# Tridiagonalisation loop of the eigensolver: rescheduling the Vector engine's work around the reflector request to the Tensor engine

A Trainium2 kernel in raw Bass, reviewed for correctness before it was run.

## The reference

~~~python
import numpy as np
import jax
import jax.numpy as jnp
def _softmax(x, axis=-1):
    return jax.nn.softmax(x, axis=axis)
def _gelu(x):
    return jax.nn.gelu(x, approximate=True)
def _silu(x):
    return jax.nn.silu(x)
def _sigmoid(x):
    return jax.nn.sigmoid(x)
def _layernorm(x, axis=-1, eps=1e-05):
    m = jnp.mean(x, axis=axis, keepdims=True)
    v = jnp.var(x, axis=axis, keepdims=True)
    return (x - m) / jnp.sqrt(v + eps)
def _scatter_add(tgt, idx, src, axis=0):
    return tgt.at[idx].add(src)
def _segment_sum(src, seg, n):
    return jax.ops.segment_sum(src, seg, n)
kernel_name = 'mk_adj_ffn_d2_adj_r2_ccca41'
def setup_inputs(seed: int=0):
    np.random.seed(seed)
    _w = jnp.asarray
    def _rec_inputs():
        import jax
        import jax.numpy as jnp
        _gk = jax.random.key(seed)
        x = -0.000125 + 0.9999 * jax.random.normal(jax.random.fold_in(_gk, 1), (128, 64, 128), jnp.float32)
        _a = jax.random.bernoulli(jax.random.fold_in(_gk, 2), 0.125, (64, 64))
        _a = jnp.logical_or(_a, jnp.swapaxes(_a, -1, -2))
        _a = jnp.logical_or(_a, jnp.eye(64, dtype=bool))
        _af = _a.astype(jnp.float32)
        _af = _af * jax.random.uniform(jax.random.fold_in(_gk, 3), (64, 64), jnp.float32, 0.05, 0.000488281)
        adj = _af
        return (x, adj)
    x, adj = _rec_inputs()
    def _L0_gnn_setup():
        import jax, jax.numpy as jnp
        import numpy as np
        B, T, D, H = (64, 1024, 128, 128)
        MAX_SKIP = 4
        def _lstm_last(Wih, Whh, bih, bhh, xs):
            N, _, Hd = xs.shape
            bias = bih + bhh
            def step(carry, x_t):
                h, c = carry
                g = x_t @ Wih.T + h @ Whh.T + bias
                i, f, gg, o = jnp.split(g, 4, axis=-1)
                c = jax.nn.sigmoid(f) * c + jax.nn.sigmoid(i) * jnp.tanh(gg)
                h = jax.nn.sigmoid(o) * jnp.tanh(c)
                return ((h, c), None)
            init = (jnp.zeros((N, Hd), xs.dtype), jnp.zeros((N, Hd), xs.dtype))
            (h_last, _), _ = jax.lax.scan(step, init, jnp.swapaxes(xs, 0, 1))
            return h_last
        key = jax.random.key(seed)
        ks = jax.random.split(key, 8)
        s = 0.05
        x = jax.random.normal(ks[0], (B, T, D), jnp.float32)
        adj = jax.random.uniform(ks[1], (T, T), jnp.float32) / T
        Wg0 = jax.random.normal(ks[2], (D, H), jnp.float32) * s
        bg0 = jnp.zeros((H,), jnp.float32)
        Wg1 = jax.random.normal(ks[3], (H, H), jnp.float32) * s
        bg1 = jnp.zeros((H,), jnp.float32)
        Wih = jax.random.normal(ks[4], (MAX_SKIP, 4 * H, H), jnp.float32) * s
        Whh = jax.random.normal(ks[5], (MAX_SKIP, 4 * H, H), jnp.float32) * s
        bih = jax.random.normal(ks[6], (MAX_SKIP, 4 * H), jnp.float32) * s
        bhh = jax.random.normal(ks[7], (MAX_SKIP, 4 * H), jnp.float32) * s
        return dict(x=x, adj=adj, Wg0=Wg0, bg0=bg0, Wg1=Wg1, bg1=bg1, Wih=Wih, Whh=Whh, bih=bih, bhh=bhh)
    _L0_gnn_all = _L0_gnn_setup()
    _L0_gnn_in = {k: v for k, v in _L0_gnn_all.items() if k in ('Wg0', 'bg0', 'Wg1', 'bg1', 'Wih', 'Whh', 'bih', 'bhh')}
    del _L0_gnn_all
    def _L0_ffn_setup():
        import jax, jax.numpy as jnp
        import numpy as np
        B, K, D = (256, 16, 128)
        E = 32
        H = int(D * 0.25)
        key = jax.random.key(seed)
        ks = jax.random.split(key, 7)
        d_rs = D ** (-0.5)
        h_rs = H ** (-0.5)
        x = jax.random.normal(ks[0], (B, K, D), dtype=jnp.float32)
        router_w = jax.random.uniform(ks[1], (E, D), jnp.float32, -d_rs, d_rs)
        router_b = jax.random.uniform(ks[2], (E,), jnp.float32, -d_rs, d_rs)
        W1 = jax.random.uniform(ks[3], (E, D, H), jnp.float32, -h_rs, h_rs)
        b1 = jax.random.uniform(ks[4], (E, H), jnp.float32, -h_rs, h_rs)
        W2 = jax.random.uniform(ks[5], (E, H, D), jnp.float32, -d_rs, d_rs)
        b2 = jax.random.uniform(ks[6], (E, D), jnp.float32, -d_rs, d_rs)
        return {'x': x, 'router_w': router_w, 'router_b': router_b, 'W1': W1, 'b1': b1, 'W2': W2, 'b2': b2}
    _L0_ffn_all = _L0_ffn_setup()
    _L0_ffn_in = {k: v for k, v in _L0_ffn_all.items() if k in ('router_w', 'router_b', 'W1', 'b1', 'W2', 'b2')}
    del _L0_ffn_all
    def _L1_gnn_setup():
        import jax, jax.numpy as jnp
        import numpy as np
        B, N, D_IN, HID, D_OUT = (64, 512, 128, 128, 128)
        key = jax.random.key(seed)
        kf, ka, kw1, kw2 = jax.random.split(key, 4)
        features = jax.random.normal(kf, (B, N, D_IN), dtype=jnp.float32)
        A = jax.random.uniform(ka, (N, N), dtype=jnp.float32)
        A = 0.5 * (A + A.T)
        lim1 = float(np.sqrt(6.0 / (D_IN + HID)))
        lim2 = float(np.sqrt(6.0 / (HID + D_OUT)))
        W1 = jax.random.uniform(kw1, (D_IN, HID), minval=-lim1, maxval=lim1, dtype=jnp.float32)
        b1 = jnp.zeros((HID,), jnp.float32)
        W2 = jax.random.uniform(kw2, (HID, D_OUT), minval=-lim2, maxval=lim2, dtype=jnp.float32)
        b2 = jnp.zeros((D_OUT,), jnp.float32)
        return {'features': features, 'A': A, 'W1': W1, 'b1': b1, 'W2': W2, 'b2': b2}
    _L1_gnn_all = _L1_gnn_setup()
    _L1_gnn_in = {k: v for k, v in _L1_gnn_all.items() if k in ('W1', 'b1', 'W2', 'b2')}
    del _L1_gnn_all
    def _L1_ffn_setup():
        import jax, jax.numpy as jnp
        import numpy as np
        TOP_K = 2
        key = jax.random.key(seed)
        ks = jax.random.split(key, 4)
        B, L, D, H, E = (8, 2048, 128, 512, 8)
        s = 0.02
        return {'x': jax.random.normal(ks[0], (B, L, D), jnp.float32), 'Wg': jax.random.normal(ks[1], (D, E), jnp.float32) * s, 'bg': jnp.zeros((E,), jnp.float32), 'W1': jax.random.normal(ks[2], (E, D, H), jnp.float32) * s, 'b1': jnp.zeros((E, H), jnp.float32), 'W2': jax.random.normal(ks[3], (E, H, D), jnp.float32) * s, 'b2': jnp.zeros((E, D), jnp.float32)}
    _L1_ffn_all = _L1_ffn_setup()
    _L1_ffn_in = {k: v for k, v in _L1_ffn_all.items() if k in ('Wg', 'bg', 'W1', 'b1', 'W2', 'b2')}
    del _L1_ffn_all
    return {'x': x, 'adj': adj, 'L0_gnn_Wg0': _L0_gnn_in['Wg0'], 'L0_gnn_bg0': _L0_gnn_in['bg0'], 'L0_gnn_Wg1': _L0_gnn_in['Wg1'], 'L0_gnn_bg1': _L0_gnn_in['bg1'], 'L0_gnn_Wih': _L0_gnn_in['Wih'], 'L0_gnn_Whh': _L0_gnn_in['Whh'], 'L0_gnn_bih': _L0_gnn_in['bih'], 'L0_gnn_bhh': _L0_gnn_in['bhh'], 'L0_ffn_router_w': _L0_ffn_in['router_w'], 'L0_ffn_router_b': _L0_ffn_in['router_b'], 'L0_ffn_W1': _L0_ffn_in['W1'], 'L0_ffn_b1': _L0_ffn_in['b1'], 'L0_ffn_W2': _L0_ffn_in['W2'], 'L0_ffn_b2': _L0_ffn_in['b2'], 'L1_gnn_W1': _L1_gnn_in['W1'], 'L1_gnn_b1': _L1_gnn_in['b1'], 'L1_gnn_W2': _L1_gnn_in['W2'], 'L1_gnn_b2': _L1_gnn_in['b2'], 'L1_ffn_Wg': _L1_ffn_in['Wg'], 'L1_ffn_bg': _L1_ffn_in['bg'], 'L1_ffn_W1': _L1_ffn_in['W1'], 'L1_ffn_b1': _L1_ffn_in['b1'], 'L1_ffn_W2': _L1_ffn_in['W2'], 'L1_ffn_b2': _L1_ffn_in['b2']}
def reference(x, adj, L0_gnn_Wg0, L0_gnn_bg0, L0_gnn_Wg1, L0_gnn_bg1, L0_gnn_Wih, L0_gnn_Whh, L0_gnn_bih, L0_gnn_bhh, L0_ffn_router_w, L0_ffn_router_b, L0_ffn_W1, L0_ffn_b1, L0_ffn_W2, L0_ffn_b2, L1_gnn_W1, L1_gnn_b1, L1_gnn_W2, L1_gnn_b2, L1_ffn_Wg, L1_ffn_bg, L1_ffn_W1, L1_ffn_b1, L1_ffn_W2, L1_ffn_b2):
    import jax
    import jax.numpy as jnp
    def _L0_gnn_ref(x, adj, Wg0, bg0, Wg1, bg1, Wih, Whh, bih, bhh):
        import jax, jax.numpy as jnp
        import numpy as np
        B, T, D, H = (64, 1024, 128, 128)
        MAX_SKIP = 4
        def _lstm_last(Wih, Whh, bih, bhh, xs):
            N, _, Hd = xs.shape
            bias = bih + bhh
            def step(carry, x_t):
                h, c = carry
                g = x_t @ Wih.T + h @ Whh.T + bias
                i, f, gg, o = jnp.split(g, 4, axis=-1)
                c = jax.nn.sigmoid(f) * c + jax.nn.sigmoid(i) * jnp.tanh(gg)
                h = jax.nn.sigmoid(o) * jnp.tanh(c)
                return ((h, c), None)
            init = (jnp.zeros((N, Hd), xs.dtype), jnp.zeros((N, Hd), xs.dtype))
            (h_last, _), _ = jax.lax.scan(step, init, jnp.swapaxes(xs, 0, 1))
            return h_last
        h = jax.nn.relu(jnp.einsum('ts,bsh->bth', adj, x @ Wg0 + bg0))
        h = jax.nn.relu(jnp.einsum('ts,bsh->bth', adj, h @ Wg1 + bg1))
        Bv, Tv, Hd = h.shape
        for p in range(1, MAX_SKIP + 1):
            nw = Tv // p
            wins = h[:, :nw * p, :].reshape(Bv * nw, p, Hd)
            last = _lstm_last(Wih[p - 1], Whh[p - 1], bih[p - 1], bhh[p - 1], wins)
            idx = jnp.arange(nw) * p + (p - 1)
            h = h.at[:, idx, :].set(last.reshape(Bv, nw, Hd))
        return h
    def _L0_ffn_ref(x, router_w, router_b, W1, b1, W2, b2):
        import jax, jax.numpy as jnp
        import numpy as np
        B, K, D = (256, 16, 128)
        E = 32
        H = int(D * 0.25)
        xf = x.reshape(-1, D)
        logits = xf @ router_w.T + router_b
        idx = jnp.argmax(logits, axis=-1)
        w1t = jnp.take(W1, idx, axis=0)
        h = jnp.einsum('nd,ndh->nh', xf, w1t) + jnp.take(b1, idx, axis=0)
        h = jax.nn.relu(h)
        w2t = jnp.take(W2, idx, axis=0)
        out = jnp.einsum('nh,nhd->nd', h, w2t) + jnp.take(b2, idx, axis=0)
        out = jax.nn.relu(out)
        return out.reshape(x.shape)
    def _L1_gnn_ref(features, A, W1, b1, W2, b2):
        import jax, jax.numpy as jnp
        import numpy as np
        B, N, D_IN, HID, D_OUT = (64, 512, 128, 128, 128)
        deg = jnp.sum(A, axis=0) + jnp.sum(A, axis=1) - jnp.diagonal(A)
        d_inv_sqrt = jnp.where(deg > 0, jax.lax.rsqrt(deg), 0.0)
        L = jnp.diag(deg) - A
        L_norm = d_inv_sqrt[:, None] * L * d_inv_sqrt[None, :]
        _, U = jnp.linalg.eigh(L_norm)
        agg = jnp.einsum('mn,bnd->bmd', U.T, features)
        h = jax.nn.relu(agg @ W1 + b1)
        out = h @ W2 + b2
        return jnp.einsum('nm,bmd->bnd', U, out)
    def _L1_ffn_ref(x, Wg, bg, W1, b1, W2, b2):
        import jax, jax.numpy as jnp
        import numpy as np
        TOP_K = 2
        B, L, D = x.shape
        E = W1.shape[0]
        xf = x.reshape(-1, D)
        gate_logits = xf @ Wg + bg
        top_w, top_i = jax.lax.top_k(gate_logits, TOP_K)
        top_w = jax.nn.softmax(top_w, axis=-1)
        w_dense = jnp.sum(jax.nn.one_hot(top_i, E, dtype=xf.dtype) * top_w[..., None], axis=1)
        out = jnp.zeros_like(xf)
        for e in range(E):
            h = jax.nn.gelu(xf @ W1[e] + b1[e], approximate=False)
            out = out + w_dense[:, e:e + 1] * (h @ W2[e] + b2[e])
        return out.reshape(B, L, D)
    x = x + _L0_gnn_ref(_layernorm(x, axis=-1), adj, L0_gnn_Wg0, L0_gnn_bg0, L0_gnn_Wg1, L0_gnn_bg1, L0_gnn_Wih, L0_gnn_Whh, L0_gnn_bih, L0_gnn_bhh)
    x = x + _L0_ffn_ref(_layernorm(x, axis=-1), L0_ffn_router_w, L0_ffn_router_b, L0_ffn_W1, L0_ffn_b1, L0_ffn_W2, L0_ffn_b2)
    x = x + _L1_gnn_ref(_layernorm(x, axis=-1), adj, L1_gnn_W1, L1_gnn_b1, L1_gnn_W2, L1_gnn_b2)
    x = x + _L1_ffn_ref(_layernorm(x, axis=-1), L1_ffn_Wg, L1_ffn_bg, L1_ffn_W1, L1_ffn_b1, L1_ffn_W2, L1_ffn_b2)
    return x
_drawn_inputs = setup_inputs
def setup_inputs(seed=0):
    import zlib
    import numpy as np
    out = dict(_drawn_inputs(seed))
    spreads = {'L0_gnn_bg0': (0.0, 0.8),
     'L0_gnn_bg1': (0.0, 0.748),
     'L1_gnn_b1': (0.0, 0.1),
     'L1_gnn_b2': (0.0, 0.1),
     'L1_ffn_bg': (0.0, 0.1),
     'L1_ffn_b1': (0.0, 0.568),
     'L1_ffn_b2': (0.0, 0.1)}
    factors = {'L0_gnn_Wg0': 8.0,
     'L0_gnn_Wg1': 7.66,
     'L0_gnn_Wih': 3.815,
     'L0_gnn_Whh': 4.927,
     'L0_ffn_b1': 3.698}
    for name, (base, spread) in spreads.items():
        noise = np.random.default_rng([zlib.crc32(name.encode()), seed]).standard_normal(out[name].shape)
        drawn = base * np.exp(spread * noise) if base else spread * noise
        out[name] = jnp.asarray(drawn.astype(out[name].dtype))
    for name, factor in factors.items():
        out[name] = (out[name] * factor).astype(out[name].dtype)
    return out
~~~

## The kernel before

This version passed the check below.

Parts that the change does not touch are left out, as marked.

~~~python
from contextlib import ExitStack
import concourse.bass as bass
from concourse import mybir
F32 = mybir.dt.float32
BF16 = mybir.dt.bfloat16
F32R = mybir.dt.float32r
I32 = mybir.dt.int32
ALU = mybir.AluOpType
ACT = mybir.ActivationFunctionType
AX = mybir.AxisListType
P = 128
D = 128
NODES = 64
BATCH = 128
TOK = BATCH * NODES
TILE = 512
NT = TOK // TILE
RING = 4
LAG = 3
GROUP = 4
SKIPS = 4
AFTER = 3
# ... lines 23 to 26 left out
EPS = 1e-5
SHIFTS = 24
PASSES = 6
PASSES_LSTM = 4
LEAF = 16
SWEEPS_LSTM, SWEEPS_FFN = 6, 5
BIG = 2.0 ** 100
class Chain:
    def __init__(self, engine, sem):
        self.engine, self.sem, self.n = engine, sem, 0
    def made(self, ins):
        self.n += 1
        ins.then_inc(self.sem, 1)
        return self.n
    def wait(self, n):
        self.engine.wait_ge(self.sem, n)
    def __call__(self, ins):
        self.wait(self.made(ins))
    def restart(self):
        self.engine.sem_clear(self.sem)
        self.n = 0
def build(nc, xT, adj, adjT, wg, bg0, bg1, wihT, whhT, bih, bhh, rwT, rb, f0w1, f0b1, f0w2, f0b2,
          g1w, g1b1, g1b2, wgate, bgate, f1w1, f1b1, f1w2, f1b2, outT):
    with ExitStack() as ctx:
        def sb(name, shape, dt=F32):
            return ctx.enter_context(nc.sbuf_tensor(name, shape, dt))
        def sem(name):
            return ctx.enter_context(nc.semaphore(name))
        X = sb("X", [P, TOK])
        with ExitStack() as first:
            Hh, WL, W11, W21, W10, W20 = (first.enter_context(nc.sbuf_tensor(name, shape, F32)) for name, shape in (
# ... lines 58 to 63 left out
        NXH, NXL = sb("NXH", [P, GROUP, TILE], F32R), sb("NXL", [P, GROUP, TILE], F32R)
        HIDH, HIDL = sb("HIDH", [P, RING, TILE], F32R), sb("HIDL", [P, RING, TILE], F32R)
        W21L = sb("W21L", [P, E1, C1, D], F32R)
        WG = sb("WG", [P, 2, D])
        BG = sb("BG", [P, 2, D])
        WIH, WHH = WL[:, 0], WL[:, 1]
        BL = sb("BL", [P, 2, SKIPS, 4])
        RW = sb("RW", [P, E0])
        RB = sb("RB", [P, E0])
# ... lines 73 to 77 left out
        WGATE = sb("WGATE", [P, E1])
        BGATE = sb("BGATE", [P, E1])
# ... lines 80 to 93 left out
        MIX_A = sb("MIX_A", [P, P])
        MIX_U = sb("MIX_U", [P, P])
        MIX_UT = sb("MIX_UT", [P, P])
        CX = sb("CX", [P, GROUP, TILE])
        SQ = sb("SQ", [P, GROUP, TILE])
        RS = sb("RS", [P, GROUP, TILE])
        NX = sb("NX", [P, GROUP, TILE])
        PS = ctx.enter_context(nc.psum_tensor("PS", [P, 8, TILE], F32))
        LG = sb("LG", [P, GROUP * 4, E0])
# ... lines 103 to 105 left out
        RSTD = sb("RSTD", [P, GROUP * 4])
        OHT = RS[0:E0, :, :]
# ... lines 108 to 112 left out
        WB, PR = SQ[:, 0:2, :], SQ[:, 2:4, :]
        BLS = sb("BLS", [P, SKIPS, 4])
        GT = (CX, SQ)
        CC, TC, HS = RS[:, 0:2, :], RS[:, 2:4, :], NX[:, 0:2, :]
# ... lines 117 to 119 left out
        ADJ = sb("ADJ", [NODES, NODES])
        ADJT = sb("ADJT", [NODES, NODES])
        mix_zero = sem("mix_zero")
        WLOADS = [
# ... lines 124 to 130 left out
        GLOADS = [(WG[:, :, :], wg), (BG[:, 0, :], bg0.partition_broadcast(P)), (BG[:, 1, :], bg1.partition_broadcast(P))]
        N_LOADS = len(WLOADS)
        G_LOADS = len(GLOADS) + 2
        AQ = sb("AQ", [NODES, 2 * NODES])
        COL = sb("COL", [NODES, 2])
        RHS = sb("RHS", [NODES, NODES + 1])
        ROWS = sb("ROWS", [NODES, NODES + 1])
        sc = sb("sc", [NODES, 24])
        VC = sb("VC", [NODES, 4])
        ROWT = sb("ROWT", [NODES, 3, NODES])
        NE2 = sb("NE2", [NODES, 2, NODES])
        TMP = sb("TMP", [NODES, 2, NODES])
        SCRATCH = sb("SCRATCH", [NODES, 15 * 3 * NODES])
        XB = SCRATCH[:, 0:NODES * SHIFTS].rearrange("p (i k) -> p i k", k=SHIFTS)
        LAM = sb("LAM", [NODES, SHIFTS])
        REC = sb("REC", [NODES, SHIFTS])
        ZZ = sb("ZZ", [NODES, 2, NODES])
        V6 = sb("V6", [NODES, 3, 2])
        AE = sb("AE", [NODES, 3])
        SC3 = sb("SC3", [NODES, 3, 3])
        lf = sb("lf", [NODES, 42, LEAF + 1])
        UU = sb("UU", [NODES, 2, NODES])
        consts = sem("consts")
        adj_chain = sem("adj_chain")
        eig_v, eig_pe, eig_act, eig_req, eig_sq = (sem(n) for n in
                                                  ("eig_v", "eig_pe", "eig_act", "eig_req", "eig_sq"))
        leaf_v, sturm_v = sem("leaf_v"), sem("sturm_v")
        mixes_ready, rows_read = sem("mixes_ready"), sem("rows_read")
        S = {}
        LN = "mean cent sq var sd rec spread norm "
# ... lines 161 to 166 left out
        L = {(p, n): sem(f"lstm{p}_{n}") for p in range(1, SKIPS + 1) for n in ("gate", "act", "fc", "ig", "c", "tc", "h")}
# ... lines 168 to 182 left out
        GATES = (0, 2, 1, 3)
# ... lines 184 to 197 left out
            sp.wait_ge(mix_zero, 1)
            for r in range(2):
                blk = slice(r * NODES, (r + 1) * NODES)
                sp.dma_start(MIX_A[blk, blk], adjT).then_inc(ld_g, 16)
            for dst, src in WLOADS:
                sp.dma_start(dst, src).then_inc(ld_w, 16)
            sp.wait_ge(mixes_ready, 1)
            for m, (mix, u) in enumerate(((MIX_U, 0), (MIX_UT, 1))):
                for r in range(2):
                    blk = slice(r * NODES, (r + 1) * NODES)
                    sp.dma_start(mix[blk, blk], UU[:, u, :]).then_inc(mixes_ready, 16)
            with sp.Fori(0, NT) as t:
                sp.wait_ge(S["f1", "out"], t + 1)
                sp.dma_start(outT[:, tok(t)], X[:, tok(t)]).then_inc(stored, 16)
            sp.wait_ge(stored, 16 * NT)
        @block.gpsimd
        def _(pool):
            g = nc.gpsimd
            ch = Chain(pool, adj_chain)
            g.memset(ident[:, :], 0.0)
            g.memset(anti[:, :], 0.0)
            g.memset(below[:, :, :], 1.0)
            g.memset(ones[:, :], 1.0)
            g.memset(mean_w[:, :], 1.0 / D)
            g.memset(eps_c[:, 0:1], EPS)
            g.memset(eps_c[:, 1:2], 1e-30)
            ch(g.memset(MIX_A[:, :], 0.0))
            g.affine_select(out=ident[:, :], in_=ident[:, :], compare_op=ALU.not_equal, fill=1.0, base=0,
                            pattern=[[-1, P]], channel_multiplier=1)
            g.affine_select(out=anti[:, :], in_=anti[:, :], compare_op=ALU.not_equal, fill=1.0, base=1,
                            pattern=[[-1, NODES]], channel_multiplier=1)
            ch(g.affine_select(out=below[:, :, :], in_=below[:, :, :], compare_op=ALU.is_gt, fill=0.0, base=0,
                               pattern=[[-1, 2], [-1, NODES]], channel_multiplier=1))
            g.drain().then_inc(consts, 1)
            g.nop().then_inc(mix_zero, 1)
            g.memset(ident_b[:, :], 0.0)
            g.memset(neg_sel[:, :, :], -BIG)
            g.memset(sel1[:, :, :, :], 1.0)
            g.memset(GW3[:, :, :, :], 0.0)
            g.iota(iota_e[:, :], [[1, E0]], base=-64, channel_multiplier=0, allow_small_or_imprecise_dtypes=True)
            g.iota(iota_k[:, :], [[1, SHIFTS]], base=1, channel_multiplier=0, allow_small_or_imprecise_dtypes=True)
            g.iota(iota_p[:, :], [[1, 1]], base=0, channel_multiplier=1, allow_small_or_imprecise_dtypes=True)
            g.memset(MIX_U[:, :], 0.0)
            ch(g.memset(MIX_UT[:, :], 0.0))
            g.affine_select(out=ident_b[:, :], in_=ident_b[:, :], compare_op=ALU.not_equal, fill=1.0, base=0,
                            pattern=[[-1, P]], channel_multiplier=1)
            ch(g.affine_select(out=neg_sel[:, :, :], in_=neg_sel[:, :, :], compare_op=ALU.is_ge, fill=0.0, base=0,
                               pattern=[[P, C0], [1, P]], channel_multiplier=-H0))
            ch(g.affine_select(out=neg_sel[:, :, :], in_=neg_sel[:, :, :], compare_op=ALU.is_gt, fill=0.0, base=H0,
                               pattern=[[-P, C0], [-1, P]], channel_multiplier=H0))
            for u in range(GROUP):
                ch(g.affine_select(out=sel1[:, u, :, :], in_=sel1[:, u, :, :], compare_op=ALU.is_ge, fill=0.0,
                                   base=-32 * u, pattern=[[-3, E1], [0, P]], channel_multiplier=1))
                ch(g.affine_select(out=sel1[:, u, :, :], in_=sel1[:, u, :, :], compare_op=ALU.is_gt, fill=0.0,
                                   base=32 * u + 3, pattern=[[3, E1], [0, P]], channel_multiplier=-1))
            g.drain().then_inc(consts, 1)
            for p in range(1, SKIPS + 1):
                windows, batches, pairs = plan(p)
                cols = windows * batches
                with pool.Fori(0, pairs) as i:
                    for t in range(p):
                        for u in range(2):
                            n = i * (2 * p) + (2 * t + u)
                            gate = lambda k: GT[u][:, k, 0:cols]
                            c, tc = CC[:, u, 0:cols], TC[:, u, 0:cols]
                            if t == 0:
                                pool.wait_ge(L[p, "act"], n + 1)
                                g.tensor_tensor(c, gate(0), gate(2), ALU.mult).then_inc(L[p, "c"], 1)
                            else:
                                pool.wait_ge(L[p, "act"], n + 1)
                                g.tensor_tensor(c, c, gate(1), ALU.mult).then_inc(L[p, "fc"], 1)
                                g.tensor_tensor(gate(0), gate(0), gate(2), ALU.mult).then_inc(L[p, "fc"], 1)
                                pool.wait_ge(L[p, "fc"], i * (4 * (p - 1)) + 4 * (t - 1) + 2 * u + 2)
                                g.tensor_tensor(c, c, gate(0), ALU.add).then_inc(L[p, "c"], 1)
                        for u in range(2):
                            n = i * (2 * p) + (2 * t + u)
                            pool.wait_ge(L[p, "tc"], n + 1)
                            h = window(p, i * 2 + u, p - 1) if t == p - 1 else wide(HS[:, u, :], p)
                            g.tensor_tensor(h, wide(GT[u][:, 3, :], p), wide(TC[:, u, :], p), ALU.mult)\
                             .then_inc(L[p, "h"], 1)
            with pool.Fori(0, NT // GROUP) as i:
                for u in range(GROUP):
                    pool.wait_ge(S["f0", "norm"], i * GROUP + u + 1)
                    g.tensor_copy(Hh[:, tok(i * GROUP + u)], NX[:, u, :]).then_inc(S["f0", "kept"], 1)
            g.nop().then_inc(S["f0", "room"], GROUP)
            with pool.Fori(0, NT // GROUP) as i:
                for u in range(GROUP):
                    t = i * GROUP + u
                    pool.wait_ge(S["f0", "relu"], i * GROUP + u + 1)
                    g.tensor_tensor(X[:, tok(t)], X[:, tok(t)], SQ[:, u, :], ALU.add).then_inc(S["f0", "room"], 1)
            pool.wait_ge(S["f0", "room"], GROUP + NT)
            g.nop().then_inc(S["f0", "out"], 1)
            for k, (w, high, low) in enumerate(((W11[:, :, :], W11H[:, :, :], W11L[:, :, :]),
                                                (W21[:, :, :, :], W21H[:, :, :, :], W21L[:, :, :, :]))):
                g.tensor_copy(high, w).then_inc(S["f1", "split"], 1)
                pool.wait_ge(S["f1", "split"], 2 * k + 1)
                g.tensor_tensor(low, w, high.bitcast(F32), ALU.subtract).then_inc(S["f1", "split"], 1)
        @block.vector
        def _(dve):
            v = nc.vector
            ch = Chain(dve, eig_v)
            dve.wait_ge(consts, 1)
            dve.wait_ge(ld_adj, 32)
            pe_n = [0]
            act_n = [0]
            def ask_pe(ins, step=None):
                pe_n[0] += 1
                ins.then_inc(eig_req, 1)
                if step is not None:
                    gnn_after_reflector(step)
                dve.wait_ge(eig_pe, pe_n[0])
            def root_twice(ins, x, out, tmp, step=None):
                act_n[0] += 1
                ins.then_inc(eig_sq, 1)
                if step is not None:
                    gnn_beside_root(step)
                dve.wait_ge(eig_act, act_n[0])
                ch(v.reciprocal(tmp, out))
                ch(v.scalar_tensor_tensor(out, tmp, x, out, ALU.mult, ALU.add))
            def blocks(x):
                return x.rearrange("p (q d) -> p q d", q=TILE // P)
            def row_bias(row):
                return row.unsqueeze(1).to_broadcast([P, TILE // P, D])
            def done(n, t):
                dve.wait_ge(S["g0", n], t + 1)
            def biased(k, src, bank, dst, t):
                done(src, t)
                v.tensor_tensor(blocks(SQ[:, t % 4, :]), blocks(PS[:, bank, :]), row_bias(BG[:, k, :]), ALU.add)\
                 .then_inc(S["g0", dst], 1)
            def gnn_beside_root(step):
                if step == 0:
                    dve.wait_ge(ld_x, 64)
                    dve.wait_ge(ld_g, 16 * G_LOADS)
                for t in tiles_at(step, 4):
                    biased(0, "y1", 4, "y1s", t)
                for t in tiles_at(step, 6):
                    biased(1, "y2", 6, "y2s", t)
            def gnn_after_reflector(step):
                for t in tiles_at(step, 0):
                    done("mean", t)
                    v.tensor_tensor(CX[:, t % 4, :], X[:, tok(t)], PS[:, 2, :], ALU.subtract).then_inc(S["g0", "cent"], 1)
                for t in tiles_at(step, 2):
                    done("sd", t)
                    cols = slice(4 * (t % 4), 4 * (t % 4) + 4)
                    v.reciprocal(RSTD[:, cols], RSTD[:, cols]).then_inc(S["g0", "rec"], 1)
                for t in tiles_at(step, 3):
                    done("spread", t)
                    v.tensor_tensor(NX[:, t % 4, :], CX[:, t % 4, :], PS[:, 3, :], ALU.mult).then_inc(S["g0", "norm"], 1)
            def s(k):
                return sc[:, k:k + 1]
            def absolute(out, x):
                return v.scalar_tensor_tensor(out, x, -1.0, x, ALU.mult, ALU.max)
            A, QT, I64 = AQ[:, 0:NODES], AQ[:, NODES:], ident[0:NODES, 0:NODES]
            ch(v.tensor_tensor(TMP[:, 0, :], ADJ[:, :], ADJT[:, :], ALU.add))
            ch(v.tensor_reduce(s(0), TMP[:, 0, :], AX.X, ALU.add))
            ch(v.tensor_tensor(TMP[:, 1, :], ADJ[:, :], I64, ALU.mult))
            ch(v.tensor_reduce(s(1), TMP[:, 1, :], AX.X, ALU.add))
            ch(v.tensor_tensor(s(2), s(0), s(1), ALU.subtract))
            root_twice(v.tensor_scalar(s(3), s(2), 1e-30, None, ALU.max), s(3), s(4), s(5))
            ch(v.reciprocal(s(5), s(4)))
            ch(v.tensor_scalar(s(6), s(2), 0.0, 2.0, ALU.is_gt, ALU.mult))
            ch(v.tensor_tensor(s(7), s(5), s(6), ALU.mult))
            ch(v.tensor_scalar(TMP[:, 0, :], I64, s(2), None, ALU.mult))
            ch(v.tensor_tensor(TMP[:, 1, :], TMP[:, 0, :], ADJT[:, :], ALU.subtract))
            ch(v.tensor_tensor(TMP[:, 0, :], TMP[:, 0, :], ADJ[:, :], ALU.subtract))
            ch(v.tensor_tensor(TMP[:, 0, :], TMP[:, 0, :], TMP[:, 1, :], ALU.add))
            ch(v.tensor_scalar(TMP[:, 0, :], TMP[:, 0, :], s(7), 0.5, ALU.mult, ALU.mult))
            ask_pe(v.tensor_scalar(TMP[:, 1, :], I64, s(7), None, ALU.mult))
            ch(v.tensor_tensor(A, TMP[:, 0, :], PS[0:NODES, 0, 0:NODES], ALU.mult))
            ch(v.tensor_tensor(A, A, I64, ALU.subtract))
            v.tensor_copy(RHS[:, 0:NODES], I64)
            ch(v.tensor_copy(QT, I64))
            for i in range(NODES - 2):
                ch(v.tensor_tensor(COL[:, 0:1], AQ[:, i:i + 1], below[:, 0, i:i + 1], ALU.mult))
                ask_pe(v.tensor_tensor(RHS[:, NODES:], AQ[:, i:i + 1], below[:, 1, i:i + 1], ALU.mult))
                ch(v.tensor_copy(ROWS[:, :], PS[0:NODES, 0, 0:NODES + 1]))
                al, tail = ROWS[:, i + 1:i + 2], ROWS[:, NODES:]
                v.tensor_scalar(s(10), al, 0.0, 0.5, ALU.is_ge, ALU.subtract)
                root_twice(v.scalar_tensor_tensor(s(8), al, al, tail, ALU.mult, ALU.add),
                           s(8), s(9), s(11), i)
                ch(v.tensor_tensor(s(11), s(9), s(10), ALU.mult))
                v.scalar_tensor_tensor(s(12), al, s(11), s(8), ALU.mult, ALU.add)
                ask_pe(v.scalar_tensor_tensor(VC[:, 0:1], I64[:, i + 1:i + 2], s(11), COL[:, 0:1],
                                              ALU.mult, ALU.add), i)
                v.tensor_scalar(s(12), s(12), 1e-30, None, ALU.max)
                ch(v.tensor_tensor(al, al, s(11), ALU.add))
                ch(v.reciprocal(s(13), s(12)))
                ch(v.scalar_tensor_tensor(s(13), tail, 0.0, s(13), ALU.is_gt, ALU.mult))
                v.tensor_scalar(VC[:, 1:2], VC[:, 0:1], s(13), -1.0, ALU.mult, ALU.mult)
                ch(v.tensor_tensor_reduce(out=TMP[:, 0, :], in0=ROWS[:, 0:NODES], in1=PS[0:NODES, 1, 0:NODES],
                                          scale=1.0, scalar=0.0, op0=ALU.mult, op1=ALU.add, accum_out=s(14)))
                v.scalar_tensor_tensor(AQ[:, :], PS[0:NODES, 1, 0:2 * NODES], VC[:, 1:2], AQ[:, :], ALU.mult, ALU.add)
                ch(v.tensor_tensor(s(15), s(13), s(14), ALU.mult))
                ch(v.scalar_tensor_tensor(s(16), VC[:, 0:1], s(15), PS[0:NODES, 1, 2 * NODES:2 * NODES + 1],
                                          ALU.mult, ALU.subtract))
                ch(v.tensor_tensor(VC[:, 2:3], s(16), s(13), ALU.mult))
                ch(v.scalar_tensor_tensor(A, ROWS[:, 0:NODES], VC[:, 2:3], A, ALU.mult, ALU.add))
            ch(v.tensor_tensor(TMP[:, 0, :], A, I64, ALU.mult))
            ch(v.tensor_tensor(TMP[:, 1, :], A, anti[:, :], ALU.mult))
            ch(v.tensor_reduce(s(1), TMP[:, 1, :], AX.X, ALU.add))
            v.tensor_copy(ROWT[:, 0, :], TMP[:, 0, :])
            v.tensor_scalar(ROWT[:, 1, :], I64, s(1), None, ALU.mult)
            ask_pe(v.tensor_scalar(ROWT[:, 2, :], anti[:, :], s(1), None, ALU.mult))
            ch(v.tensor_copy(ROWT[:, :, :], PS[0:NODES, 0, 0:3 * NODES].rearrange("p (a b) -> p a b", a=3)))
            v.nop().then_inc(rows_read, 1)
            DR, ER, EP = ROWT[:, 0, :], ROWT[:, 1, :], ROWT[:, 2, :]
            ch(v.tensor_tensor(NE2[:, 0, :], EP, EP, ALU.mult))
            ch(v.tensor_tensor(NE2[:, 1, :], ER, ER, ALU.mult))
            ch(v.tensor_scalar(NE2[:, :, :], NE2[:, :, :], 1e-30, -1.0, ALU.max, ALU.mult))
            ch(absolute(TMP[:, :, :], ROWT[:, 1:3, :]))
            ch(v.tensor_tensor(TMP[:, 0, :], TMP[:, 0, :], TMP[:, 1, :], ALU.add))
            ch(v.tensor_tensor(TMP[:, 1, :], DR, TMP[:, 0, :], ALU.add))
            ch(v.tensor_tensor(TMP[:, 0, :], DR, TMP[:, 0, :], ALU.subtract))
            ch(v.tensor_reduce(s(0), TMP[:, 0, :], AX.X, ALU.min))
            ch(v.tensor_reduce(s(1), TMP[:, 1, :], AX.X, ALU.max))
            ch(v.tensor_scalar(s(2), s(0), 1e-3, None, ALU.subtract))
            ch(v.tensor_tensor(s(3), s(1), s(2), ALU.subtract))
            ch(v.tensor_scalar(s(3), s(3), 1e-3, 1.0 / (SHIFTS + 1), ALU.add, ALU.mult))
            def lrow(k, a=0, b=LEAF):
                return lf[:, k, a:b]
            def one(k):
                return lf[:, k, 0:1]
            (DD, B, IX, W1, W2, W3, T1, T2, T3, OHL, WIN, NW, KEEP, QW, QC, BW, PP, SQP, MM, RM, GA, V, A1, A2) = \
                range(24)
            (L0, L1, L2, L3, L4, L5, L6, L7, L8, L9, L10, L11, L12, L13, L14, L15, KAP, PAR) = range(24, 42)
            m1 = LEAF - 1
            dve.wait_ge(consts, 2)
            v.memset(lf[:, 0:IX, :], 0.0)
            ch(v.memset(lf[:, IX + 1:42, :], 0.0))
            v.memset(one(PAR), 1.0)
            v.memset(lf[:, PP, 0:1], 1.0)
            ch(v.tensor_scalar(lrow(IX), iota_e[0:NODES, 0:LEAF], 64.0, None, ALU.add))
            ch(v.tensor_tensor(s(5), s(1), s(0), ALU.subtract))
            ch(v.tensor_scalar(s(5), s(5), 2e-3, 0.125, ALU.add, ALU.mult))
            ch(v.reciprocal(one(KAP), s(5)))
            ch(absolute(s(5), ER[:, m1:LEAF]))
            v.tensor_copy(lrow(W1), DR[:, 0:LEAF])
            ch(v.tensor_scalar(lrow(W2, 1), ER[:, 0:m1], one(KAP), None, ALU.mult))
            ch(v.tensor_tensor(lrow(W1, m1), lrow(W1, m1), s(5), ALU.subtract))
            ch(v.tensor_scalar(lrow(DD), lrow(W1), one(KAP), None, ALU.mult))
            ch(v.tensor_tensor(lrow(B, 1), lrow(W2, 1), lrow(W2, 1), ALU.mult))
            def bisect_and_sweep(passes, sweeps):
                with dve.Fori(0, passes):
                    st = Chain(dve, sturm_v)
                    lc = Chain(dve, leaf_v)
                    st.restart()
                    lc.restart()
                    st(v.tensor_scalar(LAM[:, :], iota_k[:, :], s(3), s(2), ALU.mult, ALU.add))
                    st(v.tensor_tensor(XB, DR.unsqueeze(2).to_broadcast([NODES, NODES, SHIFTS]),
                                       LAM[:, :].unsqueeze(1).to_broadcast([NODES, NODES, SHIFTS]), ALU.subtract))
                    sturm_n = [0]
                    def sturm_step():
                        k = sturm_n[0]
                        sturm_n[0] += 1
                        i = k // 2 + 1
                        if i >= NODES:
                            return
                        if k:
                            dve.wait_ge(sturm_v, st.n)
                        if k % 2 == 0:
                            st.made(v.reciprocal(REC[:, :], XB[:, i - 1, :]))
                        else:
                            st.made(v.scalar_tensor_tensor(XB[:, i, :], REC[:, :], NE2[:, 0, i:i + 1], XB[:, i, :],
                                                           ALU.mult, ALU.add))
                    for _ in range(sweeps):
                        lc(v.tensor_scalar(lrow(W3), lrow(DD), one(KAP), None, ALU.add))
                        lc(v.tensor_tensor(lrow(W1, 1), lrow(W3, 1), lrow(W3, 0, m1), ALU.mult))
                        lc(absolute(lrow(W1, 1), lrow(W1, 1)))
                        lc(v.scalar_tensor_tensor(lrow(T1, 1), lrow(W1, 1), 2.0 ** -48, lrow(B, 1), ALU.mult, ALU.is_lt))
                        v.tensor_tensor(lrow(B, 1), lrow(B, 1), lrow(T1, 1), ALU.mult)
                        v.scalar_tensor_tensor(lrow(W2), lrow(T1), 0.0, lrow(IX), ALU.is_equal, ALU.mult)
                        lc(v.tensor_tensor(lrow(W1), lrow(T1), lrow(IX), ALU.mult))
                        lc(v.tensor_reduce(one(L0), lrow(W1), AX.X, ALU.max))
                        v.tensor_scalar(lrow(OHL), lrow(IX), one(L0), None, ALU.is_equal)
                        lc(v.scalar_tensor_tensor(lrow(W1), lrow(IX), one(L0), lrow(W2), ALU.is_le, ALU.mult))
                        for src, tmp, dst, lo in ((DD, T1, L2, 0), (DD, T2, L3, 1), (B, T3, L4, 0)):
                            v.tensor_tensor_reduce(out=lrow(tmp, lo), in0=lrow(OHL, lo), in1=lrow(src, 0, LEAF - lo), scale=1.0,
                                                   scalar=0.0, op0=ALU.mult, op1=ALU.add, accum_out=one(dst))
                        lc(v.tensor_reduce(one(L1), lrow(W1), AX.X, ALU.max))
                        v.tensor_scalar(lrow(W3), lrow(IX), one(L1), None, ALU.is_ge)
                        v.tensor_tensor(one(L10), one(L0), one(L1), ALU.subtract)
                        v.memset(lrow(T1, 0, 1), 0.0)
                        v.tensor_scalar(one(L4), one(L4), 1e-30, None, ALU.max)
                        lc(v.tensor_scalar(one(L5), one(L3), one(L2), 0.5, ALU.subtract, ALU.mult))
                        v.tensor_scalar(one(L11), one(L10), 1.0, None, ALU.is_equal)
                        v.tensor_scalar(one(L12), one(L10), 1.5, None, ALU.is_gt)
                        v.scalar_tensor_tensor(lrow(WIN), lrow(IX), one(L0), lrow(W3), ALU.is_le, ALU.mult)
                        lc(v.scalar_tensor_tensor(one(L6), one(L5), one(L5), one(L4), ALU.mult, ALU.add))
                        v.tensor_scalar(one(L7), one(L5), 0.0, 0.5, ALU.is_ge, ALU.subtract)
                        v.tensor_scalar(one(L8), one(L6), 2.0, None, ALU.mult)
                        v.tensor_scalar(lrow(T2), lrow(WIN), one(L12), None, ALU.mult)
                        lc(v.tensor_scalar(one(L9).bitcast(I32), one(L6).bitcast(I32), 0.5, float(0x1fbd1df5), ALU.mult, ALU.add))
                        v.tensor_scalar(lrow(T3), lrow(OHL), one(L11), None, ALU.mult)
                        v.tensor_scalar(lrow(NW), lrow(T2), -1.0, 1.0, ALU.mult, ALU.add)
                        v.tensor_tensor(lrow(BW), lrow(B), lrow(T2), ALU.mult)
# ... lines 493 to 611 left out
            ch(v.tensor_tensor(lam, s(2), s(5), ALU.add))
            ask_pe(v.tensor_copy(VC[:, 0:1], lam))
            ch(v.tensor_scalar(TMP[:, 0, :], PS[0:NODES, 0, 0:NODES], 1.0, None, ALU.add))
            v.nop().then_inc(rows_read, 1)
# ... lines 616 to 618 left out
            CUTS = slice(LEAF - 1, 3 * LEAF, LEAF)
            BELOW = slice(LEAF, 3 * LEAF + 1, LEAF)
# ... lines 621 to 623 left out
            GM, EQ, CD, CU, ZD, ZU = (three(k) for k in range(9, 15))
# ... lines 625 to 709 left out
            choose(s(16), s(20), s(15), s(21))
            ask_pe(v.tensor_scalar(ZZ[:, 0, :], y, s(16), 2.0, ALU.mult, ALU.mult))
            ask_pe(v.tensor_copy(ZZ[:, 1, :], PS[0:NODES, 0, 0:NODES]))
            ch(v.tensor_copy(UU[:, :, :], PS[0:NODES, 1, 0:2 * NODES].rearrange("p (a b) -> p a b", a=2)))
            v.nop().then_inc(mixes_ready, 1)
# ... lines 715 to 740 left out
            GATE = (
# ... lines 742 to 756 left out
            DEVIATION = (
# ... lines 758 to 766 left out
            WEIGHTS = (
# ... lines 768 to 815 left out
            CHUNKS = GROUP * E1 * C1
            def main(g, n):
                for k in range(CHUNKS + LAG):
# ... lines 819 to 823 left out
                    if k >= LAG and (k - LAG) % C1 == C1 - 1:
# ... lines 825 to 831 left out
                        if e == E1 - 1:
                            last.then_inc(S["f1", "out"], 1)
                    if n is not None:
                        prepare(k, n)
            dve.wait_ge(S["g1", "out"], NT)
# ... lines 837 to 844 left out
        def _(act):
# ... lines 846 to 928 left out
            CHUNKS = GROUP * E1 * C1
# ... lines 930 to 943 left out
            def main(g, n):
                for k in range(CHUNKS + 1):
                    if k < CHUNKS:
# ... lines 947 to 955 left out
                        a(NX[:, k % RING, :], PS[:, k % 3, :], ACT.Gelu, bias=B11[:, e, c:c + 1]).then_inc(S["f1", "act"], 1)
                    if n is not None:
                        prepare(k, n)
            act.wait_ge(S["f1", "split"], 4)
# ... lines 960 to 965 left out
        def _(pe):
            mm = nc.tensor.matmul
            A, QT, I64 = AQ[:, 0:NODES], AQ[:, NODES:], ident[0:NODES, 0:NODES]
            sq = [NODES, NODES]
            requests = [0]
            def asked():
                requests[0] += 1
                pe.wait_ge(eig_req, requests[0])
            def variance(out, squares):
                for q in range(TILE // P):
# ... lines 976 to 988 left out
            def by_blocks(bank, src, weight, t, n):
                for q in range(TILE // P):
                    last = mm(PS[:, bank, q * P:(q + 1) * P], src[:, t % 4, q * P:(q + 1) * P], weight, start=True, stop=True)
                last.then_inc(S["g0", n], 1)
            def gnn_after_column(step):
                for t in tiles_at(step, 0):
                    used("sd", t)
                    mm(PS[:, 2, :], mean_w[:, :], X[:, tok(t)], start=True, stop=True).then_inc(S["g0", "mean"], 1)
                for t in tiles_at(step, 3):
                    made("rec", t)
                    used("norm", t)
                    spread(PS[:, 3, :], t % 4).then_inc(S["g0", "spread"], 1)
                for t in tiles_at(step, 5):
                    made("y1s", t)
                    used("g", t)
                    by_blocks(5, SQ, MIX_A[:, :], t, "m1")
            def gnn_after_reflector(step):
                for t in tiles_at(step, 1):
                    made("sq", t)
                    variance(PS[:, 2, 0:4], SQ[:, t % 4, :]).then_inc(S["g0", "var"], 1)
                for t in tiles_at(step, 3):
                    made("norm", t)
                    used("y1s", t)
                    by_blocks(4, NX, WG[:, 0, :], t, "y1")
                for t in tiles_at(step, 5):
                    made("g", t)
                    used("y2s", t)
                    by_blocks(6, RS, WG[:, 1, :], t, "y2")
                for t in tiles_at(step, 6):
                    made("y2s", t)
                    used("out", t)
                    by_blocks(7, SQ, MIX_A[:, :], t, "m2")
            asked()
            mm(PS[0:NODES, 0, 0:NODES], ones[0:NODES, 0:NODES], TMP[:, 1, :], start=True, stop=True).then_inc(eig_pe, 1)
            for i in range(NODES - 2):
                asked()
                mm(PS[0:NODES, 0, 0:NODES + 1], COL[:, 0:1].broadcast_to(sq), RHS[:, :], start=True, stop=True)\
                    .then_inc(eig_pe, 1)
                if i == 0:
                    pe.wait_ge(ld_x, 64)
                    pe.wait_ge(ld_g, 16 * G_LOADS)
                gnn_after_column(i)
                asked()
                mm(PS[0:NODES, 1, 0:2 * NODES], VC[:, 0:1].broadcast_to(sq), AQ[:, :], start=True, stop=True)
                mm(PS[0:NODES, 1, 2 * NODES:2 * NODES + 1], A, VC[:, 0:1], start=True, stop=True).then_inc(eig_pe, 1)
                gnn_after_reflector(i)
            asked()
            mm(PS[0:NODES, 0, 0:3 * NODES], ones[0:NODES, 0:NODES], ROWT[:, :, :], start=True, stop=True)\
                .then_inc(eig_pe, 1)
            def at(st, n, g, u=0, per=1):
                pe.wait_ge(S[st, n], g * (GROUP * per) + u + 1)
# ... lines 1040 to 1068 left out
            for p in range(1, SKIPS + 1):
# ... lines 1070 to 1072 left out
                with pe.Fori(0, pairs) as i:
                    for t in range(p):
                        for u in range(2):
# ... lines 1076 to 1079 left out
                            for k in gates:
                                ins = mm(wide(PS[:, 4 * u + k, :], p), WIH[:, p - 1, k, :], window(p, i * 2 + u, t),
                                         start=True, stop=(t == 0))
                                if t == 0:
                                    ins.then_inc(L[p, "gate"], 1)
                            if t:
                                pe.wait_ge(L[p, "h"], n - 1)
# ... lines 1087 to 1108 left out
            def experts(g):
                LAG = 2
# ... lines 1111 to 1132 left out
            asked()
            mm(PS[0:NODES, 0, 0:NODES], VC[:, 0:1].broadcast_to(sq), I64, start=True, stop=True).then_inc(eig_pe, 1)
            pe.wait_ge(rows_read, 2)
            experts(NT // GROUP - 1)
            pe.wait_ge(S["f0", "bank"], GROUP + NT)
            asked()
            mm(PS[0:NODES, 0, 0:NODES], ZZ[:, 0, :], I64, start=True, stop=True).then_inc(eig_pe, 1)
            asked()
            mm(PS[0:NODES, 1, 0:NODES], QT, ZZ[:, 1, :], start=True, stop=True)
            mm(PS[0:NODES, 1, NODES:2 * NODES], ZZ[:, 1, :], QT, start=True, stop=True).then_inc(eig_pe, 1)
            pe.wait_ge(S["f0", "out"], 1)
            pe.wait_ge(mixes_ready, 1)
            gnn("g1", G1W, (MIX_U, MIX_UT))
            CHUNKS = GROUP * E1 * C1
# ... lines 1147 to 1178 left out
            def main(g, n):
                for k in range(CHUNKS + LAG):
# ... lines 1181 to 1196 left out
                    if k >= LAG:
# ... lines 1198 to 1204 left out
                        last.then_inc(S["f1", "used"], 1)
                    if n is not None:
                        prepare(k, n)
            pe.wait_ge(S["f1", "split"], 4)
# ... lines 1209 to 1213 left out
def kernel(x, adj, L0_gnn_Wg0, L0_gnn_bg0, L0_gnn_Wg1, L0_gnn_bg1, L0_gnn_Wih, L0_gnn_Whh, L0_gnn_bih, L0_gnn_bhh,
# ... lines 1215 to 1240 left out
    args = [nc.dram_tensor(k, a.shape, mybir.dt.from_np(a.dtype), kind="ExternalInput").ap()
            for k, a in arrays.items()]
    args.append(nc.dram_tensor("outT", (D, TOK), F32, kind="ExternalOutput").ap())
# ... lines 1244 to 1247 left out
~~~

## The change

In each Householder step the Vector engine posts the reflector `VC[:, 0:1]` to the Tensor engine and then waits for two matmuls into bank 1. The change uses that wait. The scalar work that needs no matmul result (the clamp of `s(12)`, the update of `al`, the reciprocal and the masking of `s(13)`, and `VC[:, 1:2]`) now runs between the request and `dve.wait_ge(eig_pe, pe_n[0])`, ahead of the interleaved GNN slice. `ask_pe` loses its `step` argument because its only user is now written inline.

~~~diff
--- before.py
+++ after.py
@@ -299,13 +299,11 @@
             dve.wait_ge(consts, 1)
             dve.wait_ge(ld_adj, 32)
             pe_n = [0]
             act_n = [0]
-            def ask_pe(ins, step=None):
+            def ask_pe(ins):
                 pe_n[0] += 1
                 ins.then_inc(eig_req, 1)
-                if step is not None:
-                    gnn_after_reflector(step)
                 dve.wait_ge(eig_pe, pe_n[0])
             def root_twice(ins, x, out, tmp, step=None):
                 act_n[0] += 1
                 ins.then_inc(eig_sq, 1)
@@ -376,15 +374,18 @@
                 root_twice(v.scalar_tensor_tensor(s(8), al, al, tail, ALU.mult, ALU.add),
                            s(8), s(9), s(11), i)
                 ch(v.tensor_tensor(s(11), s(9), s(10), ALU.mult))
                 v.scalar_tensor_tensor(s(12), al, s(11), s(8), ALU.mult, ALU.add)
-                ask_pe(v.scalar_tensor_tensor(VC[:, 0:1], I64[:, i + 1:i + 2], s(11), COL[:, 0:1],
-                                              ALU.mult, ALU.add), i)
+                v.scalar_tensor_tensor(VC[:, 0:1], I64[:, i + 1:i + 2], s(11), COL[:, 0:1], ALU.mult, ALU.add)\
+                 .then_inc(eig_req, 1)
+                pe_n[0] += 1
                 v.tensor_scalar(s(12), s(12), 1e-30, None, ALU.max)
                 ch(v.tensor_tensor(al, al, s(11), ALU.add))
                 ch(v.reciprocal(s(13), s(12)))
                 ch(v.scalar_tensor_tensor(s(13), tail, 0.0, s(13), ALU.is_gt, ALU.mult))
                 v.tensor_scalar(VC[:, 1:2], VC[:, 0:1], s(13), -1.0, ALU.mult, ALU.mult)
+                gnn_after_reflector(i)
+                dve.wait_ge(eig_pe, pe_n[0])
                 ch(v.tensor_tensor_reduce(out=TMP[:, 0, :], in0=ROWS[:, 0:NODES], in1=PS[0:NODES, 1, 0:NODES],
                                           scale=1.0, scalar=0.0, op0=ALU.mult, op1=ALU.add, accum_out=s(14)))
                 v.scalar_tensor_tensor(AQ[:, :], PS[0:NODES, 1, 0:2 * NODES], VC[:, 1:2], AQ[:, :], ALU.mult, ALU.add)
                 ch(v.tensor_tensor(s(15), s(13), s(14), ALU.mult))
~~~

## The check

The check is the build for the chip, then a run in the instruction-level simulator with its race detector on. The run must end, and the outputs must be finite and agree with the reference within bounds. The ways it can end:

A. it passes
B. a data race: two accesses to the same memory (SBUF, PSUM or DRAM) that nothing orders, a PSUM bank conflict among them
C. a semaphore race: a wait that different increments can meet, or an increment or clear that is not ordered with a wait and can change what the wait sees
D. deadlock or hang: instructions wait on each other for ever, whether the build finds the cycle, the simulator stops, or the run times out
E. NaN or inf turns up in an output or on the way
F. wrong values: finite, but they differ from the reference by more than the check allows
G. a read of memory that was never written or still holds another tile's data, or an access out of bounds
H. the build refuses the kernel: no space, an operand or instruction that the hardware rules do not allow, or a check of the builder such as low-precision accumulation
I. the chip stops the program with an error

## The review, before the run

**Request and reply counts.** The inline form still gives one `then_inc(eig_req, 1)` and one `pe_n[0] += 1` per reflector. The PE still answers each `asked()` with one `eig_pe` increment, for the reflector on the second of its two matmuls. Each of the 62 steps therefore has two requests and two replies, as before. The next request still follows the `eig_pe` wait, so no two are outstanding. No semaphore is cleared here.

**Deadlock.** The ops moved ahead of the wait depend only on DVE results and on `eig_v`, which the DVE itself raises. `gnn_after_reflector(i)` still precedes the `eig_pe` wait. Its "mean" and "spread" inputs come from the PE's `gnn_after_column(i)`, which is issued before the second `asked()`. "sd" comes from the Scalar engine, whose input "var" the PE made in an earlier step. No new cycle appears.

**PE operands in flight.** While the PE reads `VC[:, 0:1]` and `AQ`, the DVE now writes `s(12)`, `ROWS[:, i + 1]`, `s(13)` and `VC[:, 1:2]`. The PE reads neither `ROWS` nor `sc` here. `VC[:, 1:2]` is the neighbouring 4 bytes of each row, so it does not overlap. `AQ` is still updated only after the wait.

**PSUM.** Bank 1 is read by `tensor_tensor_reduce`, the `AQ` update and the `s(16)` op, all after `eig_pe`. The GNN slice reads banks 2 and 3 under its own semaphores, which are unchanged.

**Same-engine dependencies.** Three reads stay covered:
- `VC[:, 0:1]` is read for `VC[:, 1:2]` after three `ch` waits on later DVE instructions.
- The reciprocal reads the clamped `s(12)` after the `ch` on the `al` update.
- `VC[:, 1:2]` reaches the `AQ` update after the `ch` on the reduce.

The clamp itself is different. The new order is:

1. `v.scalar_tensor_tensor(s(12), al, s(11), s(8), ALU.mult, ALU.add)` writes `s(12)` and has no increment.
2. `v.scalar_tensor_tensor(VC[:, 0:1], ...)` has `.then_inc(eig_req, 1)`. Nothing on the DVE waits on it.
3. `v.tensor_scalar(s(12), s(12), 1e-30, None, ALU.max)` reads and rewrites `s(12)`.

The last DVE wait before step 3 is the one inside `ch(v.tensor_tensor(s(11), ...))`, which precedes step 1. In the old version `ask_pe` ended in `dve.wait_ge(eig_pe, ...)`. That reply could come only after the VC write had completed, and the earlier `s(12)` write with it. This wait was what ordered step 1 before step 3, and it now stands five instructions too late. The `ch` on `al` also comes after step 3.

The Trainium skill's VectorE page says program order and the pipeline drain do not make a same-engine read-after-write safe without a semaphore. It also reports that one intervening op removed the stale read on silicon, and here the VC write intervenes. That is a timing observation, not an ordering edge a race detector would normally accept.

The rest of the visible kernel puts a wait between every DVE producer and its consumer, even with other ops between. In the leaf sweep, for example, `OHL` is written, then an `lc(...)` op completes, and only then do the reduces read it. No visible precedent leaves a read-after-write unwaited at any distance. The pair is hit at the first step, `i = 0`.

**Numerics and build.** The arithmetic and operand shapes are unchanged. If the simulator executes DVE instructions in order, the values match the old version, so a value error, NaN or unwritten read is unlikely. No new allocation or instruction form appears.

The place that deserves the least trust is the clamp of `s(12)`, immediately after the unwaited VC request. The likely report is a DVE-against-DVE race on that 4-byte column of `sc`.

A 15%, B 79%, C 2%, D 1%, E 0.5%, F 1%, G 0.5%, H 0.5%, I 0.5%

Forecast: B.

## The result

The version failed with a data race.

~~~text
RaceCondition: Single-core race (core 0)
READ(sc) without proper synchronization with prior op WRITE(sc) which is DVE instruction #30, but this READ is only synchronized with DVE instructions through #29.
Prior Instruction I-618 : DVE TensorScalarPtr wait:S[eig_v]>=23 out=[dt.float32@sc_set+12:[[24, 64], [1, 1]]] in=[dt.float32@ROWS_set+1:[[65, 64], [1, 1]], dt.float32@sc_set+11:[[24, 64], [1, 1]], dt.float32@sc_set+8:[[24, 64], [1, 1]]] op0=AluOpType.mult reverse0=False op1=AluOpType.add reverse1=False apply_transpose=False is_tensor_scalar_addr=False is_scalar_tensor_tensor=True is_tensor_tensor_scan=False negate_second_output=False 
Current Instruction I-620 : DVE TensorScalarPtr out=[dt.float32@sc_set+12:[[24, 64], [1, 1]]] in=[dt.float32@sc_set+12:[[24, 64], [1, 1]], 0.000000000000000000000000000001] op0=AluOpType.max reverse0=False op1=AluOpType.bypass reverse1=False apply_transpose=False is_tensor_scalar_addr=False is_scalar_tensor_tensor=False is_tensor_tensor_scan=False negate_second_output=False 
~~~

## The repair

A later version passed the same check. Against the failing version:

~~~diff
--- before.py
+++ after.py
@@ -372,20 +372,20 @@
                 al, tail = ROWS[:, i + 1:i + 2], ROWS[:, NODES:]
                 v.tensor_scalar(s(10), al, 0.0, 0.5, ALU.is_ge, ALU.subtract)
                 root_twice(v.scalar_tensor_tensor(s(8), al, al, tail, ALU.mult, ALU.add),
                            s(8), s(9), s(11), i)
                 ch(v.tensor_tensor(s(11), s(9), s(10), ALU.mult))
                 v.scalar_tensor_tensor(s(12), al, s(11), s(8), ALU.mult, ALU.add)
                 v.scalar_tensor_tensor(VC[:, 0:1], I64[:, i + 1:i + 2], s(11), COL[:, 0:1], ALU.mult, ALU.add)\
                  .then_inc(eig_req, 1)
                 pe_n[0] += 1
-                v.tensor_scalar(s(12), s(12), 1e-30, None, ALU.max)
                 ch(v.tensor_tensor(al, al, s(11), ALU.add))
+                ch(v.tensor_scalar(s(12), s(12), 1e-30, None, ALU.max))
                 ch(v.reciprocal(s(13), s(12)))
                 ch(v.scalar_tensor_tensor(s(13), tail, 0.0, s(13), ALU.is_gt, ALU.mult))
                 v.tensor_scalar(VC[:, 1:2], VC[:, 0:1], s(13), -1.0, ALU.mult, ALU.mult)
                 gnn_after_reflector(i)
                 dve.wait_ge(eig_pe, pe_n[0])
                 ch(v.tensor_tensor_reduce(out=TMP[:, 0, :], in0=ROWS[:, 0:NODES], in1=PS[0:NODES, 1, 0:NODES],
                                           scale=1.0, scalar=0.0, op0=ALU.mult, op1=ALU.add, accum_out=s(14)))
                 v.scalar_tensor_tensor(AQ[:, :], PS[0:NODES, 1, 0:2 * NODES], VC[:, 1:2], AQ[:, :], ALU.mult, ALU.add)
                 ch(v.tensor_tensor(s(15), s(13), s(14), ALU.mult))
~~~

## Why

**The fault.** Three lines of the changed loop body, in issue order, carry it:

1. `v.scalar_tensor_tensor(s(12), al, s(11), s(8), ALU.mult, ALU.add)` writes `sc` column 12 and carries no increment.
2. `v.scalar_tensor_tensor(VC[:, 0:1], I64[:, i + 1:i + 2], s(11), COL[:, 0:1], ALU.mult, ALU.add)` raises `eig_req`. The Vector engine does not wait on that semaphore.
3. `v.tensor_scalar(s(12), s(12), 1e-30, None, ALU.max)` reads and rewrites column 12.

The last Vector wait before line 3 is the one inside `ch(v.tensor_tensor(s(11), s(9), s(10), ALU.mult))`, and it comes before line 1. No wait stands between the write and the read.

**The numbers in the message.** The trip can be counted out from `eig_v`.

- Before the loop, 18 instructions go through `ch`. That includes the two inside the first `root_twice`; the last is the copy into `QT`.
- In trip `i = 0`, the `COL` product is 19, the copy into `ROWS` is 20, the two inside `root_twice` are 21 and 22, and the `s(11)` product is 23.

The reported writer carries `wait:S[eig_v]>=23` and writes `sc_set+12`, so it is line 1 of the first trip.

Counting every visible Vector instruction, with or without an increment, makes the `s(11)` product #29 and line 1 #30. This count includes no GNN work at this point. `tiles_at` is left out, but the match with the tool's numbers fits that. "Only synchronized with DVE instructions through #29" is therefore the wait for 23. The reader, I-620, takes 1e-30 with `op0=AluOpType.max`, which is line 3.

**Why the earlier version was ordered.** There `ask_pe` ended in `dve.wait_ge(eig_pe, pe_n[0])` before the clamp. The Tensor engine replies only after line 2 has raised `eig_req`, so the wait also covered line 1, which was issued before line 2. The change moved the wait below the clamp to overlap work with the matmuls. The order between lines 1 and 3 had rested on that wait alone.

**The repair.** Two edits act together:

- The clamp now stands after `ch(v.tensor_tensor(al, al, s(11), ALU.add))`. That call waits for the completion of a Vector instruction issued after line 1, so line 1 is covered when the clamp reads column 12.
- The clamp itself is wrapped in `ch`. In the failing version the `ch` on `al` followed the clamp and so covered the reciprocal's read of `s(12)`. With the two swapped, `ch(v.reciprocal(s(13), s(12)))` comes directly after the clamp and would repeat the same fault without the wrap. The swap without the wrap was not run.

The repair adds a completion wait on `eig_v` between producer and consumer, so it cures the missing order rather than hiding it from the checker. `Chain` counts the extra increment in `self.n`.

**What the repair left as it was.** The inlined request, `pe_n[0] += 1`, the moved `VC[:, 1:2]` line, `gnn_after_reflector(i)` and the late `dve.wait_ge(eig_pe, pe_n[0])` are untouched by the repair, and that version passed. The late wait took away the old order, but with the clamp moved and wrapped the check accepted the overlap itself. The repaired version also writes `al` with no wait after line 1 reads it, and the check accepted that, so this same-engine write after read was not the objection.

**Not settled.** No output values of the failing version are shown. Wrapping line 1 in `ch` should also order the pair, but that was not run.

## On a chip

Harm on a chip is possible in principle but not shown for this pair. The Trainium skill's VectorE page says a same-engine read after write with no semaphore can return stale data on trn2, yet also that one intervening Vector instruction removed the stale read in the cases measured, and here the `VC[:, 0:1]` instruction intervenes. If the clamp did read stale bytes, `s(13)` and the reflector's scaling would be wrong.

## The review in hindsight

The review forecast B and named the pair the tool reported. The deciding step was writing out the three instructions in issue order and asking which Vector wait last precedes the clamp: "The last DVE wait before step 3 is the one inside `ch(v.tensor_tensor(s(11), ...))`, which precedes step 1." That is the tool's "through #29". It also saw that the old `eig_pe` wait had been ordering the pair, and it placed the fault at `i = 0`, which the count of 23 on `eig_v` confirms.

It checked three other reads separately and found them covered, and the passing repair leaves those covers in place apart from the clamp and its neighbour. It weighed the skill's remark about one intervening instruction as timing on silicon rather than an edge the detector would accept; the run bore that out. No real flaw shows in the argument about this pair.

## What to carry to other kernels

When a wait is moved later to overlap work, list every read or write issued before its old place and every read or write that now runs before its new place. A wait on another engine's reply may also have been the only thing ordering two instructions of the same engine. For each relocated read, name a completion wait or an explicit drain that stands between the producer and the read and covers the producer; an unwaited instruction in between did not satisfy the race detector. When two instructions are swapped to gain such a wait, check again what the moved wait used to cover.
